# A change to a kernel

A Trainium2 kernel in raw Bass. Each change is traced through the code before it is run; then its result is given, and at the end why.

## The inputs

The reference program's inputs, by name, type and shape:

~~~text
L0_attn_x: float32 [8, 512, 128]
L0_attn_Wq: float32 [128, 128]
L0_attn_bq: float32 [128]
L0_attn_Wdown: float32 [128, 32]
L0_attn_bdown: float32 [32]
L0_attn_Wup: float32 [32, 256]
L0_attn_bup: float32 [256]
L0_attn_Wout: float32 [128, 128]
L0_attn_bout: float32 [128]
L0_ffn_w_gate: int32 [384, 128]
L0_ffn_w_up: int32 [384, 128]
L0_ffn_w_down: int32 [128, 384]
L1_attn_hormone_vectors: float32 [2, 64]
L1_attn_norm_w: float32 [128]
L1_attn_in_proj_w: float32 [128, 512]
L1_attn_conv_w: float32 [256, 4]
L1_attn_conv_b: float32 [256]
L1_attn_x_proj_w: float32 [256, 96]
L1_attn_dt_proj_w: float32 [64, 256]
L1_attn_dt_proj_b: float32 [256]
L1_attn_A_log: float32 [256, 16]
L1_attn_D: float32 [256]
L1_attn_out_proj_w: float32 [256, 128]
L1_ffn_Wg: float32 [128, 8]
L1_ffn_Ws1: float32 [128, 256]
L1_ffn_Ws3: float32 [128, 256]
L1_ffn_Ws2: float32 [256, 128]
L1_ffn_We1: float32 [8, 128, 256]
L1_ffn_We3: float32 [8, 128, 256]
L1_ffn_We2: float32 [8, 256, 128]
~~~

## The kernel

This version passes the check below. Parts that the changes do not touch are left out, as marked.

~~~python
from contextlib import ExitStack
import numpy as np
import concourse.bass as bass
from concourse import mybir
F32 = mybir.dt.float32
BF16 = mybir.dt.bfloat16
I32 = mybir.dt.int32
U32 = mybir.dt.uint32
ALU = mybir.AluOpType
ACT = mybir.ActivationFunctionType
AX = mybir.AxisListType
B, T, D = 8, 512, 128
TT = T // 128
HALF = TT // 2
H, DH = 16, 8
# ... lines 16 to 18 left out
DI, N = 256, 16
ST = DI // 128
GROUPS = DI * N // 128
CONV = 4
RDT = 64
E = 8
# ... lines 25 to 34 stand in the diff
        self.sem, self.per, self.by = sem, per, by
        self.start = 2 * per * by
    def at(self, b, n=None):
        n = self.per if n is None else n
        return (b + 1) * (self.per * self.by) + n * self.by
def constants():
# ... lines 41 to 48 left out
    ident = np.eye(128, dtype=np.float32)
# ... lines 50 to 71 left out
    route = np.concatenate([E - np.arange(E), 256 * np.arange(GT), up_to, np.arange(NTILE)]).astype(np.float32)
# ... lines 73 to 85 left out
def program(nc, io, out):
    with ExitStack() as ctx:
        def sem(name):
            return ctx.enter_context(nc.semaphore(name))
        def sb(name, shape, dt=F32):
            return ctx.enter_context(nc.sbuf_tensor(name, shape, dt))
        def internal(name, shape):
            return nc.dram_tensor(name, shape, F32, kind="Internal").ap()
        ident = sb("ident", [128, 128])
# ... lines 95 to 100 left out
        a_log = sb("a_log", [128, GROUPS])
        gather = sb("gather", [128, 4, 32])
        shared_w = sb("shared_w", [128, 3 * FF1])
        conv_b = vecs[:, 0:ST]
        dt_b = vecs[:, ST:2 * ST]
        d_skip = vecs[:, 2 * ST:3 * ST]
        w_loaded = sem("w_loaded")
        layer1_loads = [(win[:], io["win"]), (wx[:], io["wx"]), (wdt[:], io["wdt"]), (wo1[:], io["wo1"]), (vecs[:], io["vecs"]),
                        (a_log[:], io["a_log"]), (gather[:], io["c_gather"]), (shared_w[:], io["wmoe"][E])]
# ... lines 110 to 116 stand in the diff
        def hold(eng):
            eng.sem_inc(own_wait, 1)
        first = dict(
            spread=sb("spread", [96, 4, 128], BF16), a_neg=sb("a_neg", [128, GROUPS]), wtap=sb("wtap", [128, CONV, DI]),
            ht=sb("y_ht", [128, 2, CONV - 1 + T]), ur=sb("ur", [128, ST, T]), u0=sb("u0", [128, ST, T]))
# ... lines 122 to 128 stand in the diff
        with ExitStack() as left, ExitStack() as right:
            one = layer1(nc, ctx, left, right, io, moe, out, ident, w_loaded, len(layer1_loads), hold, first, w, banks, begin,
                         zero["done"])
            with nc.Block() as block:
                @block.sync
                def _(sp):
# ... lines 135 to 139 left out
                def _(pool):
# ... lines 141 to 145 left out
                def _(act):
# ... lines 147 to 151 left out
                def _(dve):
# ... lines 153 to 157 left out
                def _(pe):
# ... lines 159 to 162 left out
def layer0(nc, outer, left, right, io, moe, ident, norm_w, w_loaded, layer1_loads, hold, first, w, banks, begin):
    def sb(name, shape, dt=F32):
        return left.enter_context(nc.sbuf_tensor(name, shape, dt))
    def early(name, shape, dt=F32):
        return right.enter_context(nc.sbuf_tensor(name, shape, dt, side="right"))
    def count(name, per, by=1):
        return Count(outer.enter_context(nc.semaphore(name)), per, by)
    NX, NT, NV, NP = 4, 3, 3, 8
    position, tile_expert, rows, second = moe["position"], moe["tile_expert"], moe["slots"], moe["second"]
# ... lines 172 to 221 left out
    xt = sb("xt", [128, NT, T])
# ... lines 223 to 237 left out
    hid = sb("hid", [128, FT0, T])
    zeros = sb("zeros", [128, 4 * (D + 1)])
    prefer = route_c[:, 0:E]
    ramp = route_c[:, E:E + GT]
    up_to = route_c[:, E + GT:E + GT + E * E].rearrange("p (a b) -> p a b", a=E)
    tile_ramp = route_c[:, E + GT + E * E:]
    wg_i = qb[:, 0, 0, 0:FF0].bitcast(I32)
    wu_i = qb[:, 0, 1, 0:FF0].bitcast(I32)
    wd_i = qb[:, 0, 2, 0:FT0 * D].bitcast(I32)
# ... lines 247 to 253 stand in the diff
    small_loads = [(ident[:], "c_ident"), (wq[:], "wq"), (wdown[:], "wdown"), (wup[:], "wup"), (wout[:], "wout"),
                   (bq[:], "bq"), (bdown[:], "bdown"), (rope[:], "c_rope"),
# ... lines 256 to 274 left out
    turned = count("turned", 6)
# ... lines 276 to 297 left out
    gated = count("gated0", FT0)
    up_full = count("up_full0", FT0)
    hidden_done = count("hidden_done0", FT0)
    acc_full = count("acc_full0", 1)
# ... lines 302 to 314 left out
    route = count("route0", 32)
# ... lines 316 to 320 left out
    rq_d = nc.dram_tensor("rq_rows", (4, DH, 4, T), F32, kind="Internal").ap()
# ... lines 322 to 328 left out
    def sync(sp):
        start(sp, [*x_in, rq_out, *qb_in, stacked, xr_out, xt2_out, ht2_out])
        def begin_loads():
# ... lines 332 to 335 left out
            sp.dma_start(bout[:], io["bout"].to_broadcast([128, D])).then_inc(loaded0, 16)
            for b in (2, 3, 4):
                sp.dma_start(x[:, b - 1], x_d[b - 1]).then_inc(x_in[b - 1].sem, 16)
        def repeat_q(b):
            sp.wait_ge(turned.sem, turned.at(b, 3))
# ... lines 341 to 350 left out
            for i in range(4):
                sp.wait_ge(products.sem, products.at(b - 1, i + 1))
                hold(sp)
                rows = rq_d[i].rearrange("d c t -> d (c t)").unsqueeze(0).to_broadcast([H, DH, 4 * T])
                sp.dma_start(qb[:, i].rearrange("p c t -> p (c t)"), rows).then_inc(qb_in[i].sem, 16)
# ... lines 356 to 363 left out
        def load(b):
            sp.dma_start(x[:, (b - 1) % NX], x_d[b - 1]).then_inc(x_in[(b - 1) % NX].sem, 16)
        def store_pre(b):
            for ready, out_sem, to, tile in ((xr_done, xr_out, moe["xr"], xr), (xt2_copied, xt2_out, moe["xt"], xt2),
# ... lines 368 to 371 left out
        def clear(i):
            sp.wait_ge(made, MADE)
            hold(sp)
            for grp in range(2):
                to = moe["rows"][grp][CLEAR * i:CLEAR * i + CLEAR].rearrange("(p a r) c -> p a (r c)", p=128, r=4)
                sp.dma_start(to, zeros[:].unsqueeze(1).to_broadcast([128, CLEAR // 512, 4 * (D + 1)])).then_inc(zeroed, 16)
        def main(layer1):
# ... lines 379 to 382 left out
            sp.dma_start(wtap[:], io["taps"].unsqueeze(0).to_broadcast([128, CONV, DI])).then_inc(w_loaded, 16)
# ... lines 384 to 423 left out
    def gpsimd(pool):
# ... lines 425 to 453 left out
        def residual(b):
            pool.wait_ge(pre_done.sem, pre_done.at(b, 2))
            pool.wait_ge(xr_out.sem, xr_out.at(b - 1))
            nc.gpsimd.tensor_tensor(xr[:], x1[:, b % 2], rows[:, TT * (b - 1):TT * b, 0:D], ALU.add).then_inc(xr_done.sem, 1)
# ... lines 458 to 505 left out
    def scalar(act):
# ... lines 507 to 534 left out
        def gate(b, f):
            act.wait_ge(gate_full.sem, gate_full.at(b, f + 1))
            if f == 0:
                act.wait_ge(acc_full.sem, acc_full.at(b - 1))
            nc.scalar.activation(hid[:, f], p_a1[:], ACT.Silu, scale=1.0 / 127.0).then_inc(gated.sem, 1)
# ... lines 540 to 552 left out
        def main(layer1):
# ... lines 554 to 560 left out
            for b in range(1, B + 2):
                new, old, pre, last, after = b <= B, 1 < b, b > 2, b == B, b == B + 1
# ... lines 563 to 629 left out
    def vector(dve):
# ... lines 631 to 752 left out
        def choose(grp):
            done = lambda n: route.at(grp + 1, n)
            wide = lambda a: a.unsqueeze(2).to_broadcast([128, GT, E])
            def after(n):
# ... lines 757 to 791 left out
        def place(grp):
            done = lambda n: route.at(grp + 1, n)
            def after(n):
# ... lines 795 to 823 left out
        def main(layer1):
# ... lines 825 to 837 left out
            for b in range(1, B + 2):
                new, old, pre, after = b <= B, 1 < b, b > 2, b == B + 1
# ... lines 840 to 906 left out
    def tensor(pe):
# ... lines 908 to 961 left out
        def sum_exp(b):
            pe.wait_ge(exp_done.sem, exp_done.at(b))
            if b > 1:
                pe.wait_ge(gated.sem, gated.at(b - 1))
# ... lines 966 to 968 left out
        def spread_exp(b, n):
            e, c, j, pair, hh = head(n)
# ... lines 971 to 975 left out
            nc.tensor.matmul(p_eb[:, n % 2], over_d[:, hh], stack[:, j, pair], start=True, stop=True).then_inc(eb_full.sem, 1)
        def sum_values(b, e):
            pe.wait_ge(weighed.sem, weighed.at(b, 4 * e + 4))
            if e == 0:
# ... lines 980 to 982 left out
                if b == B - 1:
                    pe.wait_ge(route.sem, route.at(1, 26))
# ... lines 985 to 988 left out
        def ffn_gate(b, f):
            if f:
                pe.wait_ge(gated.sem, gated.at(b, f))
# ... lines 992 to 997 left out
            nc.tensor.matmul(p_a1[:], wg[:, bass.ts(f, 128)], xt[:, b % NT], start=True, stop=True).then_inc(gate_full.sem, 1)
        def ffn_up(b, f):
# ... lines 1000 to 1003 left out
            nc.tensor.matmul(p_a0[:], wu[:, bass.ts(f, 128)], xt[:, b % NT], start=True, stop=True).then_inc(up_full.sem, 1)
        def project_out(b):
# ... lines 1006 to 1012 left out
            ins.then_inc(acc_full.sem, 1)
# ... lines 1014 to 1028 left out
        def ranks(grp):
            pe.wait_ge(route.sem, route.at(grp + 1, 15))
            pe.wait_ge(eg_done.sem, eg_done.at(B - 2 if grp == 0 else B))
# ... lines 1032 to 1035 left out
            nc.tensor.matmul(p_acc[:, GT * E:GT * E + E], ones[:], mask_sum[:], start=True, stop=True).then_inc(ranked.sem, 1)
        def main(layer1):
# ... lines 1038 to 1046 left out
            for b in range(1, B + 2):
                new, old, pre, last, after = b <= B, 1 < b, b > 2, b == B, b == B + 1
# ... lines 1049 to 1153 left out
    done = dict(x1=x1_done, scored=scored, route=route, sent=sent, xr_out=xr_out, xt2_out=xt2_out, ht2_out=ht2_out)
    return dict(sync=sync, gpsimd=gpsimd, scalar=scalar, vector=vector, tensor=tensor, done=done)
def layer1(nc, outer, left, right, io, moe, out, ident, w_loaded, n_loads, hold, first, w, banks, begin, before):
    def sb(name, shape, dt=F32):
        return left.enter_context(nc.sbuf_tensor(name, shape, dt))
    def early(name, shape, dt=F32):
        return right.enter_context(nc.sbuf_tensor(name, shape, dt, side="right"))
# ... lines 1161 to 1169 stand in the diff
    AHEAD = 3
    BY_VECTOR = (3, 6, 9, 12, 15)
    SEG = GROUPS // ST
    shared, position, tile_expert, slots, second = w["shared"], moe["position"], moe["tile_expert"], moe["slots"], moe["second"]
    xt = early("y_xt", [128, 2, T])
# ... lines 1175 to 1191 left out
    spread, a_neg, ht, wtap, ur = (first[n] for n in ("spread", "a_neg", "ht", "wtap", "ur"))
    sz, b_rep, c_rep = ([early(f"{n}0", [128, *shape]), None] for n, shape in (("sz", [ST, T]), ("b_rep", [T]), ("c_rep", [T])))
# ... lines 1194 to 1210 stand in the diff
    ht_in = [count(f"ht_in{i}", 1, 16) for i in range(2)]
    bc_out = count("bc_out", 1, 16)
# ... lines 1213 to 1235 left out
    hc_done = count("hc_done", GROUPS // 2)
    hc_too = count("hc_too", len(BY_VECTOR))
    gathered = count("gathered", GROUPS // 4)
    y1_done = count("y1_done", ST)
    y_done = count("y_done", ST)
    acc_full = count("acc_full", ST)
    res_done = count("res_done", 1)
    g_full = count("g_full", 1)
    g_read = count("g_read", 1)
# ... lines 1245 to 1251 stand in the diff
    os_done = count("os_done", 1)
    os_out = [count(f"os_out{i}", 1, 16) for i in range(NO)]
# ... lines 1254 to 1256 left out
    stored = outer.enter_context(nc.semaphore("y_stored"))
    out_d = out.rearrange("b (t p) d -> b p t d", p=128)
# ... lines 1259 to 1273 stand in the diff
                          ([(7, 15 + 17 * n // 12) for n in range(12)] + [(8, 8 * n // 5) for n in range(20)],
                           ((5, 0), (6, 0), (5, 1), (6, 1), (8, 0), (7, 0), (8, 1), (7, 1)))):
# ... lines 1276 to 1280 left out
    def bank(b, n):
        return p_du[:, n - U0] if b == 1 and n in (U0, U1) else p_misc[:]
# ... lines 1283 to 1285 left out
    def sync(sp):
        start(sp, [*xt_in, *ht_in, bc_out, bc_in, *stacked, *dt_out, *decays_in, *wm_in, *xg_in, *os_out])
        def load_ht(b):
            sp.wait_ge(prep_full.sem, prep_full.at(b - 2, Z1))
            hold(sp)
# ... lines 1291 to 1321 stand in the diff
            if i == 0:
                if s:
# ... lines 1324 to 1342 left out
        def load_decays(b, q):
# ... lines 1344 to 1351 left out
            if n in (2, QS):
                for kk in range(2):
                    sp.wait_ge((before["sent"] if n == 2 else sent)[kk], 16 * GT)
# ... lines 1355 to 1357 left out
            rows = dt_d[b % 2, s, 8 * i:8 * i + 8].unsqueeze(1).to_broadcast([8, N, 4 * T])
            sp.dma_start(home(n), rows).then_inc(decays_in[quad(n)].sem, 16)
# ... lines 1360 to 1365 left out
        def repeat_bc(b, p):
# ... lines 1367 to 1372 left out
            for i, tile in enumerate((b_rep, c_rep)):
                rows = bc_d[N * i:N * i + N].unsqueeze(0).to_broadcast([128 // N, N, T])
                sp.dma_start(tile[p][:], rows).then_inc(bc_in.sem, 16)
# ... lines 1376 to 1381 left out
        def wait_tail():
            sp.wait_ge(before["route"].sem, before["route"].at(2))
# ... lines 1384 to 1387 left out
        def load_xr(i):
# ... lines 1389 to 1395 left out
            sp.dma_start(xr[:, these], moe["xr"][these].rearrange("b p t d -> p b (t d)")).then_inc(xr_in[i], 16)
        def batch(b, p, old, new, nxt, tail):
            for k in range(GROUPS):
                if tail:
# ... lines 1400 to 1411 stand in the diff
                    load_decays(b, (k + 10) // 4)
                if b == 4 and k == 30:
# ... lines 1414 to 1424 stand in the diff
                if nxt:
                    if k == 10:
# ... lines 1427 to 1439 left out
        def main(tail):
            sp.wait_ge(before["x1"].sem, before["x1"].at(B))
            hold(sp)
            load_decays(1, 2)
# ... lines 1444 to 1450 stand in the diff
        start(pool, [dt_step, hc_done, y_done])
        def steps(b, p, s):
# ... lines 1453 to 1455 left out
            nc.gpsimd.tensor_tensor(dtu[:, 0, s], ez[:, s], rz[:, s], ALU.add).then_inc(dt_step.sem, 1)
# ... lines 1457 to 1459 left out
            nc.gpsimd.tensor_tensor(dtu[:, 1, s], dtu[:, 0, s], u[p][:, s], ALU.mult).then_inc(dt_step.sem, 1)
        def times_c(b, p, i):
# ... lines 1462 to 1464 left out
            n = (GROUPS * (b - 1) + 2 * i) % NA
            nc.gpsimd.tensor_tensor(hs[:, n:n + 2], hs[:, n:n + 2], c_rep[p][:].unsqueeze(1).to_broadcast([128, 2, T]), ALU.mult)\
                .then_inc(hc_done.sem, 1)
# ... lines 1468 to 1476 stand in the diff
                hold(pool)
            if kk == 1 and t == 0:
                pool.wait_ge(sent[0], 16 * GT)
                nc.gpsimd.tensor_copy(slots[:, GT:2 * GT, D], second[:, 1]).then_inc(second_set, 1)
                pool.wait_ge(second_set, 1)
                hold(pool)
            nc.gpsimd.indirect_dma_start(moe["rows"][1], bass.IndirectOffsetOnAxis(ap=position[:, 1, kk, t:t + 1], axis=0),
                                         slots[:, GT + t], None).then_inc(sent[kk], 16)
        def fetch(b, kk, t):
            grp, i = divmod(b - 1, 4)
            if t == 0:
                if kk:
                    pool.wait_ge(brought[b - 1], 16 * TT)
# ... lines 1490 to 1496 stand in the diff
            nc.gpsimd.indirect_dma_start(xr[:, b - 1, t], None, moe["sums"][grp],
                                         bass.IndirectOffsetOnAxis(ap=position[:, grp, kk, TT * i + t:TT * i + t + 1], axis=0),
                                         compute_op=ALU.add).then_inc(brought[b - 1], 16)
        def batch(b, p, old, new, nxt, tail):
            q = 1 - p
            for k in range(GROUPS):
                if tail:
                    tail(k)
                turn = GROUPS * (b - 1) + k - 14
# ... lines 1506 to 1519 left out
        def main(tail):
            schedule(batch, tail)
            for kk in range(2):
                pool.wait_ge(before["sent"][kk], 16 * GT)
                pool.wait_ge(sent[kk], 16 * GT)
        return dict(steps=steps), main
    def scalar(act):
        start(act, [prep_free, z_done, u_done, sp_exp, sp_one, sp_ln, part1, part2, da_done, g_read, xg_copied, os_done])
        def copy_out(b, n, to, rows=slice(0, 128), func=ACT.Copy, **how):
            act.wait_ge(prep_full.sem, prep_full.at(b, n))
            nc.scalar.activation(to, bank(b, n)[rows, :], func, **how).then_inc(prep_free.sem, 1)
        def convolved(b, s):
            act.wait_ge(u_done.sem, u_done.at(b - 1, s + 1))
            copy_out(b, U0 + s, ur[:, s], func=ACT.Identity, bias=w["conv_b"][:, s:s + 1])
        def gated(b, s):
            act.wait_ge(z_done.sem, z_done.at(b - 1))
            copy_out(b, Z0 + s, zr[:, s])
        def silu_u(b, p):
            act.wait_ge(prep_free.sem, prep_free.at(b, U1))
            act.wait_ge(y1_done.sem, y1_done.at(b - 2))
            for s in range(ST):
                nc.scalar.activation(u[p][:, s], ur[:, s], ACT.Silu).then_inc(u_done.sem, 1)
        def silu_z(b, p):
            act.wait_ge(prep_free.sem, prep_free.at(b, Z1))
            act.wait_ge(y_done.sem, y_done.at(b - 2))
            nc.scalar.activation(sz[p][:], zr[:], ACT.Silu).then_inc(z_done.sem, 1)
# ... lines 1546 to 1548 left out
        def dt_in(b, s):
# ... lines 1550 to 1553 left out
            nc.scalar.activation(az[:, s], p_misc[:], ACT.Abs, bias=w["dt_b"][:, s:s + 1]).then_inc(prep_free.sem, 1)
# ... lines 1555 to 1559 left out
        def one_more(b):
            act.wait_ge(sp_exp.sem, sp_exp.at(b))
            act.wait_ge(part3.sem, part3.at(b - 1))
            nc.scalar.activation(wz, ez, ACT.Copy, bias=1.0).then_inc(sp_one.sem, 1)
# ... lines 1564 to 1566 left out
        def first_part(b, s):
            act.wait_ge(dt_step.sem, dt_step.at(b, 2 * s + 2))
            act.wait_ge(stacked[s].sem, stacked[s].at(b - 1))
            nc.scalar.activation(part[:, s, 0], dtu[:, 1, s], ACT.Copy).then_inc(part1.sem, 1)
        def second_part(b, s):
            act.wait_ge(rest1.sem, rest1.at(b, s + 1))
            nc.scalar.activation(part[:, s, 1], rest[:, s], ACT.Copy).then_inc(part2.sem, 1)
        def decay(b, k):
# ... lines 1575 to 1581 left out
            decay_of = home(n)[:, bass.ts(j, T)]
            nc.scalar.activation(decay_of, decay_of, ACT.Exp, scale=a_neg[:, g:g + 1]).then_inc(da_done.sem, 1)
# ... lines 1584 to 1599 stand in the diff
            q = 1 - p
            for k in range(GROUPS):
                if tail:
                    tail(k)
                if new and k + AHEAD < GROUPS:
# ... lines 1605 to 1623 stand in the diff
                    silu_u(b + 1, q)
# ... lines 1625 to 1627 left out
                if k in (11, 13):
# ... lines 1629 to 1636 stand in the diff
                if k in (21, 25):
                    second_part(b + 1, (k - 21) // 4)
        def main(tail):
            act.wait_ge(before["x1"].sem, before["x1"].at(B))
            schedule(batch, tail)
        return dict(ahead=AHEAD, convolved=convolved, gated=gated, silu_u=silu_u, silu_z=silu_z, copy_xd=copy_xd, dt_in=dt_in, exp_z=exp_z,
                    one_more=one_more, log_in=log_in, first_part=first_part, second_part=second_part, decay=decay), main
    def vector(dve):
        start(dve, [sp_step, rest1, part3, dbu_done, scanned, hc_too, y1_done, half_done, res_done])
        def softplus_cut(b):
            dve.wait_ge(sp_one.sem, sp_one.at(b))
            nc.vector.scalar_tensor_tensor(ez, wz, -1.0, ez, ALU.add, ALU.subtract).then_inc(sp_step.sem, 1)
# ... lines 1649 to 1660 left out
        def inject(b, p, k):
# ... lines 1662 to 1664 left out
            nc.vector.tensor_tensor(p_du[:, k % 2], p_du[:, k % 2], b_rep[p][:], ALU.mult).then_inc(dbu_done.sem, 1)
        def scan(b, k):
# ... lines 1667 to 1670 left out
            if n >= NA and n % 4 == 0:
                dve.wait_ge(gathered.sem, gathered.at(b, k // 4 - 2) if k >= 8 else gathered.at(b - 1, GROUPS // 4 - 2 + k // 4))
            nc.vector.tensor_tensor_scan(hs[:, n % NA], home(8 * (b - 1) + k // 4)[:, bass.ts(j, T)], p_du[:, k % 2],
                                         0.0, ALU.mult, ALU.add).then_inc(scanned.sem, 1)
        def times_c(p, i):
            dve.wait_ge(scanned.sem, scanned.at(B, 2 * i + 2))
            n = (GROUPS * (B - 1) + 2 * i) % NA
            nc.vector.tensor_tensor(hs[:, n:n + 2], hs[:, n:n + 2], c_rep[p][:].unsqueeze(1).to_broadcast([128, 2, T]), ALU.mult)\
# ... lines 1679 to 1692 stand in the diff
            dve.wait_ge(xr_in[(b - 1) // 4], 16)
            if b == B:
                dve.wait_ge(brought[b - 1], 16 * 2 * TT)
            nc.vector.tensor_tensor(xr[:, b - 1], p_acc[:].rearrange("p (t d) -> p t d", t=TT), xr[:, b - 1], ALU.add)\
                .then_inc(res_done.sem, 1)
        def batch(b, p, old, new, nxt, tail):
            q = 1 - p
            for k in range(GROUPS):
                if new:
                    inject(b, p, k)
                    scan(b, k)
                if b == B and k % 2 and k // 2 in BY_VECTOR:
# ... lines 1705 to 1711 stand in the diff
                if old and k == 9:
                    result(b - 1)
                if new and k == 20:
# ... lines 1715 to 1728 left out
    def tensor(pe):
# ... lines 1730 to 1732 left out
        def project_u(b, n, taps):
            if taps[0] == 0:
                if n and b > 1:
                    free(b, U0)
                if n == 0:
                    free(b - 1, DT1)
                    pe.wait_ge(ht_in[b % 2].sem, ht_in[b % 2].at((b + 1) // 2))
            for k in taps:
                ins = nc.tensor.matmul(bank(b, U0 + n)[:, :], wtap[:, k, bass.ts(n, 128)], ht[:, b % 2, k:k + T], start=(k == 0), stop=(k == CONV - 1))
            if taps[-1] == CONV - 1:
                ins.then_inc(prep_full.sem, 1)
        def project_z(b, n):
            if n:
                free(b, Z0)
            else:
                free(b, U1)
            nc.tensor.matmul(p_misc[:], w["win"][:, bass.ts(ST + n, 128)], ht[:, b % 2, CONV - 1:], start=True, stop=True)\
                .then_inc(prep_full.sem, 1)
# ... lines 1751 to 1756 left out
        def dt_proj(b, s):
            free(b, XD + s)
            nc.tensor.matmul(p_misc[:], w["wdt"][:, bass.ts(s, 128)], xd[0:RDT], start=True, stop=True).then_inc(prep_full.sem, 1)
        def spread_du(b, k):
# ... lines 1761 to 1763 left out
            pe.wait_ge(scanned.sem, scanned.at(b, k - 1) if k >= 2 else scanned.at(b - 1, GROUPS - 1 + k))
            nc.tensor.matmul(p_du[:, k % 2], spread[:, i], block_in[:, (2 * b + s) % NB, j], start=True, stop=True).then_inc(du_full.sem, 1)
        def gather_y(b, q):
# ... lines 1767 to 1774 left out
            for k in range(4 * q, 4 * q + 4):
# ... lines 1776 to 1825 stand in the diff
                ins = nc.tensor.matmul(p_acc[:, bass.ts(t, D)], yt[:, s, bass.ts(t, 128)], w["wo1"][:, s], start=False, stop=(s == ST - 1 and t == TT - 1))
            ins.then_inc(acc_full.sem, 1)
        def batch(b, p, old, new, nxt, tail):
            q = 1 - p
            for k in range(GROUPS):
                if new and k + 1 < GROUPS:
                    spread_du(b, k + 1)
                if nxt and k + 1 == GROUPS:
# ... lines 1834 to 1858 stand in the diff
                if old and k == 3:
# ... lines 1860 to 1866 stand in the diff
            schedule(batch, tail)
        return dict(project_u=project_u, project_z=project_z, x_proj=x_proj, dt_proj=dt_proj), main
# ... lines 1869 to 1909 left out
def kernel(**inputs):
# ... lines 1911 to 1914 left out
    io = {n: nc.dram_tensor("in_" + n, v.shape, mybir.dt.from_np(v.dtype), kind="ExternalInput").ap() for n, v in arrays.items()}
# ... lines 1916 to 1918 left out
~~~

## The check

Each version is built for the chip and then run in the instruction-level simulator with its race detector on. The run must end, and the outputs must be finite and agree with the reference within bounds. A version can fail by a data race, a semaphore race, a deadlock, NaN or inf, wrong values, a read of memory that it has not written, or a refusal by the build. The simulator fills memory that was never written with NaN and refuses most reads of bytes that still belong to an earlier tile.

## Change 1, to the kernel above

~~~diff
--- before.py
+++ after.py
@@ -25,10 +25,11 @@
 FF1 = 256
 FT1 = FF1 // 128
 GT = 4 * TT
-NTILE = 4 * T * 2 // 256 + E
+NTILE = 4 * T * 2 // 256 + E - 1
+NPAIR = (NTILE + 1) // 2
 CLEARS = 4
-CLEAR = NTILE * 256 // CLEARS
-TILES = 8
+CLEAR = NPAIR * 512 // CLEARS
+PAIRS = 4
 EPS = 1e-5
 class Count:
     def __init__(self, sem, per, by=1):
@@ -110,7 +111,7 @@
         moe = dict(
             slots=sb("slots", [128, B * TT, D + 1]), second=sb("second", [128, 2, GT]),
             position=sb("position", [128, 2, 2, GT], U32), tile_expert=sb("tile_expert", [128, 2, NTILE], I32),
-            rows=[internal(f"moe_rows{i}", (NTILE * 256, D + 1)) for i in range(2)],
+            rows=[internal(f"moe_rows{i}", (NPAIR * 512, D + 1)) for i in range(2)],
             sums=[internal(f"moe_sums{i}", (NTILE * 256, D)) for i in range(2)],
             xr=internal("moe_xr", (B, 128, TT, D)), xt=internal("moe_xt", (B, 128, T)), ht=internal("moe_ht", (B, 128, T)))
         own_wait = sem("own_wait")
@@ -122,7 +123,7 @@
         begin = dict(begun=sem("begun"), negated=sem("negated"), tapped=sem("tapped"))
         w = dict(win=win, wx=wx, wdt=wdt, wo1=wo1, conv_b=conv_b, dt_b=dt_b, d_skip=d_skip, a_log=a_log, gather=gather, shared=shared_w)
         banks = {n: ctx.enter_context(nc.psum_tensor(n, shape, F32)) for n, shape in
-                 (("p_s_du", [128, 2, T]), ("p_k_misc", [128, T]), ("p_acc_o", [128, T]), ("p_a0_g", [128, T]), ("p_a1_u", [128, T]),
+                 (("p_s_du", [128, 2, T]), ("p_k_misc", [128, T]), ("p_acc_o", [128, T]), ("p_a_gu", [128, 2, T]),
                   ("p_eb_y_acc", [128, 2, T]))}
         with ExitStack() as left, ExitStack() as right:
             zero = layer0(nc, ctx, left, right, io, moe, ident, norm_w[:, 0:1], w_loaded, layer1_loads, hold, first, w, banks, begin)
@@ -247,7 +248,8 @@
     over_d_f = qb[0:96, 0, 3, 0:256]
     not_below_f = qb[:, 0, 3, 256:384]
     spread_f = qb[0:96, 1, 0, :]
-    p_s, p_k, p_acc, p_a0, p_a1, p_eb = (banks[n] for n in ("p_s_du", "p_k_misc", "p_acc_o", "p_a0_g", "p_a1_u", "p_eb_y_acc"))
+    p_s, p_k, p_acc, p_a, p_eb = (banks[n] for n in ("p_s_du", "p_k_misc", "p_acc_o", "p_a_gu", "p_eb_y_acc"))
+    p_a0, p_a1 = p_a[:, 0], p_a[:, 1]
     spread, a_neg, wtap, ht = (first[n] for n in ("spread", "a_neg", "wtap", "ht"))
     loaded0 = outer.enter_context(nc.semaphore("loaded0"))
     setup = outer.enter_context(nc.semaphore("setup"))
@@ -1161,9 +1163,9 @@
     def count(name, per, by=1):
         return Count(outer.enter_context(nc.semaphore(name)), per, by)
     NA = 12
-    NR = 5
-    NX = 6
-    NO = 4
+    NR = 3
+    NX = 3
+    NO = 2
     NB = 3
     Q4 = 6
     QS = 30
@@ -1194,17 +1196,16 @@
     xr = sb("y_xr", [128, B, TT, D])
     decays[3] = xr[:, B // 2:].rearrange("p b t d -> p (b t d)")
     yt = sb("yt", [128, ST, T])
-    wm = sb("wm", [128, NR, 3 * FF1])
-    xg = sb("xg", [128, NX, 2, D + 1])
-    xgt = sb("xgt", [128, 2, 256])
+    wm = sb("wm", [128, NR, 2, 3 * FF1])
+    xg = sb("xg", [128, NX, 4, D + 1])
+    xgt = sb("xgt", [128, 2, 2, 256])
     hs = sb("hs", [128, NA, T])
-    y1 = sb("y1", [128, T])
     sg = sb("sg", [128, 2, T])
     hid = sb("y_hid", [128, 2, T])
-    os = sb("os", [128, NO, 2, D])
+    os = sb("os", [128, NO, 4, D])
     u = [first["u0"], sb("u1", [128, ST, T])]
     sz[1], b_rep[1], c_rep[1] = sb("sz1", [128, ST, T]), sb("b_rep1", [128, T]), sb("c_rep1", [128, T])
-    p_du, p_misc, p_o, p_g, p_u = (banks[n] for n in ("p_s_du", "p_k_misc", "p_acc_o", "p_a0_g", "p_a1_u"))
+    p_du, p_misc, p_o, p_gu = (banks[n] for n in ("p_s_du", "p_k_misc", "p_acc_o", "p_a_gu"))
     p_y, p_acc = banks["p_eb_y_acc"][:, 0], banks["p_eb_y_acc"][:, 1]
     xr_in = [outer.enter_context(nc.semaphore(f"xr_in{i}")) for i in range(2)]
     xt_in = [count(f"xt_in{i}", 1, 16) for i in range(2)]
@@ -1245,7 +1246,7 @@
     u_full = count("u_full", 1)
     half_done = count("half_done", 1)
     down_done = count("down_done", 1)
-    wm_in = [count(f"wm_in{i}", 1, 16) for i in range(NR)]
+    wm_in = [count(f"wm_in{i}", 2, 16) for i in range(NR)]
     xg_in = [count(f"xg_in{i}", 1, 16) for i in range(NX)]
     xg_turned = count("xg_turned", 1)
     xg_copied = count("xg_copied", 1)
@@ -1259,15 +1260,26 @@
     bc_d = nc.dram_tensor("bc", (2 * N, T), F32, kind="Internal").ap()
     dt_d = nc.dram_tensor("dt_rows", (2, ST, 32, 4 * T), F32, kind="Internal").ap()
     order = [(s, j, i) for s in range(ST) for i in range(4) for j in range(4)]
+    TURN, GATE = (9, 15, 21, 28), (4, 12, 18, 24, 30)
+    ROWS, WEIGHTS = (1, 6, 13, 21), (4, 10, 16, 22)
+    TAPS = {14: (0, (0,)), 16: (0, (1,)), 17: (0, (2, 3)), 20: (1, (0, 1)), 22: (1, (2,)), 23: (1, (3,))}
     plan = []
     for b in range(1, B + 1):
-        for m in range(FT1 + TILES):
-            tile = TILES * (b - 1) + m - FT1 if m >= FT1 else None
-            if tile is None or tile < 2 * NTILE:
-                plan.append((GROUPS * (b - 1) + 10 + m * GROUPS // (FT1 + TILES), b, m, tile, len(plan) + 1))
-    tile_unit = {tile: v for _, _, _, tile, v in plan if tile is not None}
-    def due(b, k, ahead):
-        return [unit[1:] for unit in plan if unit[0] == GROUPS * (b - 1) + k + ahead]
+        for m in range(1 + PAIRS):
+            pair = PAIRS * (b - 1) + m - 1 if m else None
+            if pair is None or pair < 2 * NPAIR:
+                plan.append((GROUPS * (b - 1) + GATE[m], b, pair, len(plan) + 1))
+    pair_unit = {pair: v for _, _, pair, v in plan if pair is not None}
+    shared_unit = {b: v for _, b, pair, v in plan if pair is None}
+    def due(b, k, after):
+        return [unit[1:] for unit in plan if unit[0] + after == GROUPS * (b - 1) + k]
+    def pair_at(b, k, slots):
+        pair = PAIRS * (b - 1) + slots.index(k) if k in slots else 2 * NPAIR
+        return [pair] if pair < 2 * NPAIR else []
+    def turned(pair):
+        return p_o if pair else p_gu[:, 0]
+    def size(pair):
+        return 1 if pair is not None and pair % NPAIR == NTILE // 2 else 2
     bring = {}
     for places, pairs in (([(4, 16 + 2 * n) for n in range(8)] + [(5, 1 + 5 * n // 2) for n in range(12)] + [(6, 1 + 5 * n // 2) for n in range(12)],
                            ((1, 0), (2, 0), (1, 1), (3, 0), (2, 1), (4, 0), (3, 1), (4, 1))),
@@ -1291,31 +1303,36 @@
             sp.dma_start(ht[:, b % 2, CONV - 1:], moe["ht"][b - 1]).then_inc(ht_in[b % 2].sem, 16)
         def load_xt(b):
             if b > 2:
-                sp.wait_ge(u_full.sem, u_full.at(next(v for _, c, m, _, v in plan if c == b - 2 and m == 1)))
+                sp.wait_ge(u_full.sem, u_full.at(shared_unit[b - 2]))
                 hold(sp)
             sp.dma_start(xt[:, b % 2], moe["xt"][b - 1]).then_inc(xt_in[b % 2].sem, 16)
         def load_rows(j):
-            grp, i = divmod(j, NTILE)
+            grp, i = divmod(j, NPAIR)
             if j >= NX:
                 sp.wait_ge(os_done.sem, os_done.at(j - NX + 1))
             if grp and i == 0:
                 for kk in range(2):
                     sp.wait_ge(sent[kk], 16 * GT)
             hold(sp)
-            sp.dma_start(xg[:, j % NX], moe["rows"][grp][256 * i:256 * i + 256].rearrange("(s p) c -> p s c", p=128)).then_inc(xg_in[j % NX].sem, 16)
+            n = size(j)
+            sp.dma_start(xg[:, j % NX, 0:2 * n], moe["rows"][grp][512 * i:512 * i + 256 * n].rearrange("(s p) c -> p s c", p=128))\
+                .then_inc(xg_in[j % NX].sem, 16)
         def load_weights(j):
-            grp, i = divmod(j, NTILE)
+            grp, i = divmod(j, NPAIR)
             r = j % NR
             if j >= NR:
-                sp.wait_ge(down_done.sem, down_done.at(tile_unit[j - NR]))
+                sp.wait_ge(down_done.sem, down_done.at(pair_unit[j - NR]))
                 hold(sp)
-            expert = sp.value_load(tile_expert[0:1, grp, i:i + 1], min_val=0, max_val=E)
-            sp.dma_start(wm[:, r], io["wmoe"][bass.ds(expert, 1)].rearrange("o p c -> p (o c)")).then_inc(wm_in[r].sem, 16)
-        def store_tile(j):
-            grp, i = divmod(j, NTILE)
+            for t in range(2):
+                e = 2 * i + min(t, size(j) - 1)
+                expert = sp.value_load(tile_expert[0:1, grp, e:e + 1], min_val=0, max_val=E)
+                sp.dma_start(wm[:, r, t], io["wmoe"][bass.ds(expert, 1)].rearrange("o p c -> p (o c)")).then_inc(wm_in[r].sem, 16)
+        def store_pair(j):
+            grp, i = divmod(j, NPAIR)
+            n = size(j)
             sp.wait_ge(os_done.sem, os_done.at(j + 1))
             hold(sp)
-            sp.dma_start(moe["sums"][grp][256 * i:256 * i + 256].rearrange("(s p) d -> p s d", p=128), os[:, j % NO])\
+            sp.dma_start(moe["sums"][grp][512 * i:512 * i + 256 * n].rearrange("(s p) d -> p s d", p=128), os[:, j % NO, 0:2 * n])\
                 .then_inc(os_out[j % NO].sem, 16)
         def stack(b, s, i):
             made = (part1, part2, part3)[i]
@@ -1400,12 +1417,10 @@
                     tail(k)
                     if k == 23:
                         load_xr(0)
-                for _, _, j, _ in due(b, k, 14):
-                    if j is not None:
-                        load_rows(j)
-                for _, _, j, _ in due(b, k, 12):
-                    if j is not None:
-                        load_weights(j)
+                for j in pair_at(b, k, ROWS):
+                    load_rows(j)
+                for j in pair_at(b, k, WEIGHTS):
+                    load_weights(j)
                 if b == 1 and k in (4, 8, 12, 15, 18):
                     load_decays(1, {4: 3, 8: 4, 12: 5, 15: 6, 18: 7}[k])
                 if 1 < b <= B and k % 4 == 2 and k < 20:
@@ -1414,11 +1429,11 @@
                     load_xr(1)
                 if nxt and k % 4 == 2 and k > 20:
                     load_decays(b + 1, (k - 22) // 4)
-                for _, _, j, _ in due(b, k, -4):
+                for _, j, _ in due(b, k, 11):
                     if j is not None:
-                        store_tile(j)
+                        store_pair(j)
                 if b + 2 <= B:
-                    if k == 4:
+                    if k == 0:
                         load_ht(b + 2)
                     if k == 12:
                         load_xt(b + 2)
@@ -1444,7 +1459,7 @@
             schedule(batch, tail)
             sp.wait_ge(stored, 16 * B)
             for i in range(NO):
-                sp.wait_ge(os_out[i].sem, os_out[i].at(2 * NTILE // NO))
+                sp.wait_ge(os_out[i].sem, os_out[i].at(2 * NPAIR // NO))
         return dict(load_ht=load_ht, load_xt=load_xt, store_bc=store_bc, repeat_bc=repeat_bc, store_dt=store_dt, load_decays=load_decays,
                     stack=stack), main
     def gpsimd(pool):
@@ -1468,9 +1483,8 @@
         def gate_y(b, p, s):
             pool.wait_ge(y1_done.sem, y1_done.at(b, s + 1))
             if s == 0:
-                pool.wait_ge(acc_full.sem, acc_full.at(b - 1))
                 pool.wait_ge(z_done.sem, z_done.at(b))
-            nc.gpsimd.tensor_tensor(yt[:, s], y1[:], sz[p][:, s], ALU.mult).then_inc(y_done.sem, 1)
+            nc.gpsimd.tensor_tensor(yt[:, s], yt[:, s], sz[p][:, s], ALU.mult).then_inc(y_done.sem, 1)
         def send(kk, t):
             if kk == 0 and t == 0:
                 pool.wait_ge(before["route"].sem, before["route"].at(2))
@@ -1490,7 +1504,7 @@
                 else:
                     pool.wait_ge(xr_in[grp], 16)
                     for n in range(NO):
-                        pool.wait_ge(os_out[n].sem, os_out[n].at((grp + 1) * NTILE // NO))
+                        pool.wait_ge(os_out[n].sem, os_out[n].at((grp + 1) * NPAIR // NO))
                     if b < B:
                         pool.wait_ge(res_done.sem, res_done.at(b))
                 hold(pool)
@@ -1584,16 +1598,18 @@
         def copy_xg(j):
             act.wait_ge(xg_turned.sem, xg_turned.at(j + 1))
             if j >= 2:
-                act.wait_ge(u_full.sem, u_full.at(tile_unit[j - 2]))
-            nc.scalar.activation(xgt[:, j % 2], p_g[:, 0:256], ACT.Copy).then_inc(xg_copied.sem, 1)
-        def gate(v):
+                act.wait_ge(u_full.sem, u_full.at(pair_unit[j - 2]))
+            n = size(j)
+            nc.scalar.activation(xgt[:, j % 2, 0:n], turned(j)[:, 0:256 * n].rearrange("p (t r) -> p t r", t=n), ACT.Copy).then_inc(xg_copied.sem, 1)
+        def gate(v, j):
             act.wait_ge(g_full.sem, g_full.at(v))
-            act.wait_ge(half_done.sem, half_done.at(v - 2))
-            nc.scalar.activation(sg[:, v % 2], p_g[:], ACT.Silu).then_inc(g_read.sem, 1)
+            act.wait_ge(half_done.sem, half_done.at(v - 1))
+            n = size(j)
+            nc.scalar.activation(sg[:, 0:n], p_gu[:, 0:n], ACT.Silu).then_inc(g_read.sem, 1)
         def weigh(v, j):
             act.wait_ge(down_done.sem, down_done.at(v))
             act.wait_ge(os_out[j % NO].sem, os_out[j % NO].at(j // NO))
-            for i in range(2):
+            for i in range(2 * size(j)):
                 ins = nc.scalar.activation(os[:, j % NO, i], p_o[:, bass.ts(i, 128)], ACT.Copy, scale=xg[:, j % NX, i, D:D + 1])
             ins.then_inc(os_done.sem, 1)
         def batch(b, p, old, new, nxt, tail):
@@ -1605,19 +1621,19 @@
                     decay(b, k + AHEAD)
                 if nxt and k + AHEAD >= GROUPS:
                     decay(b + 1, k + AHEAD - GROUPS)
-                for _, _, j, v in due(b, k, 7):
-                    if j is not None:
-                        copy_xg(j)
-                for _, _, j, v in due(b, k, 6):
-                    gate(v)
-                for _, _, j, v in due(b, k, -1):
+                for j in pair_at(b, k - 1, TURN):
+                    copy_xg(j)
+                if k != 13:
+                    for _, j, v in due(b, k, 1) + (due(b, k, 2) if k == 14 else []):
+                        gate(v, j)
+                for _, j, v in due(b, k, 8):
                     if j is not None:
                         weigh(v, j)
                 if b + 2 <= B:
-                    if k in (24, 26):
-                        convolved(b + 2, (k - 24) // 2)
-                    if k in (28, 30):
-                        gated(b + 2, (k - 28) // 2)
+                    if k in (18, 24):
+                        convolved(b + 2, (k - 18) // 6)
+                    if k in (27, 30):
+                        gated(b + 2, (k - 27) // 3)
                 if not nxt:
                     continue
                 if k == 5:
@@ -1629,8 +1645,8 @@
                     dt_in(b + 1, (k - 11) // 2)
                 if k == 13:
                     exp_z(b + 1)
+                    one_more(b + 1)
                 if k == 14:
-                    one_more(b + 1)
                     log_in(b + 1)
                 if k in (19, 23):
                     first_part(b + 1, (k - 19) // 4)
@@ -1679,14 +1695,15 @@
                 .then_inc(hc_too.sem, 1)
         def skip(b, p, s):
             dve.wait_ge(gathered.sem, gathered.at(b, 4 * s + 4))
-            dve.wait_ge(y_done.sem, y_done.at(b, s) if s else y_done.at(b - 1))
-            nc.vector.scalar_tensor_tensor(y1[:], u[p][:, s], w["d_skip"][:, s:s + 1], p_y[:], ALU.mult, ALU.add)\
+            dve.wait_ge(acc_full.sem, acc_full.at(b - 1, s + 1))
+            nc.vector.scalar_tensor_tensor(yt[:, s], u[p][:, s], w["d_skip"][:, s:s + 1], p_y[:], ALU.mult, ALU.add)\
                 .then_inc(y1_done.sem, 1)
         def half(v, j):
             dve.wait_ge(g_read.sem, g_read.at(v))
             dve.wait_ge(u_full.sem, u_full.at(v))
-            dve.wait_ge(down_done.sem, down_done.at(v - 2))
-            nc.vector.scalar_tensor_tensor(hid[:, v % 2], p_u[:], 1.0 / 3.0 if j is None else 1.0, sg[:, v % 2], ALU.mult, ALU.mult)\
+            dve.wait_ge(down_done.sem, down_done.at(v - 1))
+            n = size(j)
+            nc.vector.scalar_tensor_tensor(hid[:, 0:n], p_gu[:, 0:n], 1.0 / 3.0 if j is None else 1.0, sg[:, 0:n], ALU.mult, ALU.mult)\
                 .then_inc(half_done.sem, 1)
         def result(b):
             dve.wait_ge(acc_full.sem, acc_full.at(b))
@@ -1705,7 +1722,7 @@
                     times_c(p, k // 2)
                 if tail:
                     tail(k)
-                for _, _, j, v in due(b, k, 4):
+                for _, j, v in due(b, k, 4):
                     half(v, j)
                 if old and k == 4:
                     skip(b - 1, q, 1)
@@ -1776,50 +1793,63 @@
                 s, j, i = order[k]
                 ins = nc.tensor.matmul(p_y[32 * j:32 * j + 32], w["gather"][:, i], hs[:, (GROUPS * (b - 1) + k) % NA], start=(i == 0), stop=(i == 3))
             ins.then_inc(gathered.sem, 1)
-        def turn_tile(v, j):
+        def turn_pair(j):
             pe.wait_ge(xg_in[j % NX].sem, xg_in[j % NX].at(j // NX + 1))
-            pe.wait_ge(g_read.sem, g_read.at(v - 1))
-            for i in range(2):
-                ins = nc.tensor.transpose(p_g[:, bass.ts(i, 128)], xg[:, j % NX, i, 0:D], ident[:])
+            if j == 0:
+                pe.wait_ge(half_done.sem, half_done.at(shared_unit[1]))
+            if j == 1:
+                pe.wait_ge(before["route"].sem, before["route"].at(2, 27))
+            if j % PAIRS == 1:
+                pe.wait_ge(xg_copied.sem, xg_copied.at(j))
+            pe.wait_ge(os_done.sem, os_done.at(j - 1 if j % PAIRS else j))
+            for i in range(2 * size(j)):
+                ins = nc.tensor.transpose(turned(j)[:, bass.ts(i, 128)], xg[:, j % NX, i, 0:D], ident[:])
             ins.then_inc(xg_turned.sem, 1)
-        def gate(v, b, m, j):
+        def gate(v, b, j, t):
             if j is None:
-                if m == 0:
+                if t == 0:
                     pe.wait_ge(xt_in[b % 2].sem, xt_in[b % 2].at((b + 1) // 2))
-                pe.wait_ge(g_read.sem, g_read.at(v - 1))
-                nc.tensor.matmul(p_g[:], shared[:, bass.ts(m, 128)], xt[:, b % 2], start=True, stop=True).then_inc(g_full.sem, 1)
-                return
-            pe.wait_ge(wm_in[j % NR].sem, wm_in[j % NR].at(j // NR + 1))
-            pe.wait_ge(xg_copied.sem, xg_copied.at(j + 1))
-            for f in range(FT1):
-                ins = nc.tensor.matmul(p_g[:, bass.ts(f, 256)], wm[:, j % NR, bass.ts(f, 128)], xgt[:, j % 2], start=True, stop=True)
-            ins.then_inc(g_full.sem, 1)
-        def up(v, b, m, j):
-            pe.wait_ge(half_done.sem, half_done.at(v - 1))
+                    pe.wait_ge(half_done.sem, half_done.at(v - 1))
+                ins = nc.tensor.matmul(p_gu[:, t], shared[:, bass.ts(t, 128)], xt[:, b % 2], start=True, stop=True)
+            elif t < size(j):
+                if t == 0:
+                    pe.wait_ge(wm_in[j % NR].sem, wm_in[j % NR].at(j // NR + 1))
+                    pe.wait_ge(xg_copied.sem, xg_copied.at(j + 1))
+                    pe.wait_ge(half_done.sem, half_done.at(v - 1))
+                for f in range(FT1):
+                    ins = nc.tensor.matmul(p_gu[:, t, bass.ts(f, 256)], wm[:, j % NR, t, bass.ts(f, 128)], xgt[:, j % 2, t], start=True, stop=True)
+            if t == size(j) - 1:
+                ins.then_inc(g_full.sem, 1)
+        def up(v, b, j, t):
+            if t == 0:
+                pe.wait_ge(g_read.sem, g_read.at(v))
             if j is None:
-                nc.tensor.matmul(p_u[:], shared[:, FF1 + 128 * m:FF1 + 128 * m + 128], xt[:, b % 2], start=True, stop=True)\
-                    .then_inc(u_full.sem, 1)
-                return
-            for f in range(FT1):
-                ins = nc.tensor.matmul(p_u[:, bass.ts(f, 256)], wm[:, j % NR, FF1 + 128 * f:FF1 + 128 * f + 128], xgt[:, j % 2],
-                                       start=True, stop=True)
-            ins.then_inc(u_full.sem, 1)
-        def down(v, b, m, j):
-            pe.wait_ge(half_done.sem, half_done.at(v))
+                ins = nc.tensor.matmul(p_gu[:, t], shared[:, FF1 + 128 * t:FF1 + 128 * t + 128], xt[:, b % 2], start=True, stop=True)
+            elif t < size(j):
+                for f in range(FT1):
+                    ins = nc.tensor.matmul(p_gu[:, t, bass.ts(f, 256)], wm[:, j % NR, t, FF1 + 128 * f:FF1 + 128 * f + 128], xgt[:, j % 2, t],
+                                           start=True, stop=True)
+            if t == size(j) - 1:
+                ins.then_inc(u_full.sem, 1)
+        def down(v, b, j, t):
+            if t == 0:
+                pe.wait_ge(half_done.sem, half_done.at(v))
             if j is None:
-                if m == 0:
+                if t == 0:
                     pe.wait_ge(res_done.sem, res_done.at(b - 1))
-                for t in range(TT):
-                    ins = nc.tensor.matmul(p_acc[:, bass.ts(t, D)], hid[:, v % 2, bass.ts(t, 128)],
-                                           shared[:, 2 * FF1 + 128 * m:2 * FF1 + 128 * m + 128], start=(m == 0 and t == 0), stop=False)
+                for i in range(TT):
+                    ins = nc.tensor.matmul(p_acc[:, bass.ts(i, D)], hid[:, t, bass.ts(i, 128)],
+                                           shared[:, 2 * FF1 + 128 * t:2 * FF1 + 128 * t + 128], start=(t == 0 and i == 0), stop=False)
+            elif t < size(j):
+                if t == 0:
+                    pe.wait_ge(os_done.sem, os_done.at(j))
+                    pe.wait_ge(xg_copied.sem, xg_copied.at(j + 1 if j % PAIRS == PAIRS - 1 else j + 2))
+                for i in range(2):
+                    for f in range(FT1):
+                        ins = nc.tensor.matmul(p_o[:, bass.ts(2 * t + i, 128)], hid[:, t, 256 * f + 128 * i:256 * f + 128 * i + 128],
+                                               wm[:, j % NR, t, 2 * FF1 + 128 * f:2 * FF1 + 128 * f + 128], start=(f == 0), stop=(f == FT1 - 1))
+            if t == size(j) - 1:
                 ins.then_inc(down_done.sem, 1)
-                return
-            pe.wait_ge(os_done.sem, os_done.at(j))
-            for i in range(2):
-                for f in range(FT1):
-                    ins = nc.tensor.matmul(p_o[:, bass.ts(i, 128)], hid[:, v % 2, 256 * f + 128 * i:256 * f + 128 * i + 128],
-                                           wm[:, j % NR, 2 * FF1 + 128 * f:2 * FF1 + 128 * f + 128], start=(f == 0), stop=(f == FT1 - 1))
-            ins.then_inc(down_done.sem, 1)
         def out_proj(b, s):
             pe.wait_ge(y_done.sem, y_done.at(b, s + 1))
             for t in range(TT):
@@ -1834,25 +1864,25 @@
                     spread_du(b + 1, 0)
                 if tail:
                     tail(k)
-                for _, m, j, v in due(b, k, 7):
-                    if j is not None:
-                        turn_tile(v, j)
-                for c, m, j, v in due(b, k, 6):
-                    gate(v, c, m, j)
-                if b + 2 <= B:
-                    if 22 <= k <= 25:
-                        project_u(b + 2, (k - 22) // 2, ((0, 1), (2, 3))[(k - 22) % 2])
-                    if k in (27, 29):
-                        project_z(b + 2, (k - 27) // 2)
                 if nxt:
                     if k == 8:
                         x_proj(b + 1, q)
                     if k in (10, 12):
                         dt_proj(b + 1, (k - 10) // 2)
-                for c, m, j, v in due(b, k, 5):
-                    up(v, c, m, j)
-                for c, m, j, v in due(b, k, 0):
-                    down(v, c, m, j)
+                for t in range(2):
+                    for c, j, v in due(b, k, t):
+                        gate(v, c, j, t)
+                    for c, j, v in due(b, k, 3 + t):
+                        up(v, c, j, t)
+                    for c, j, v in due(b, k, 6 + t):
+                        down(v, c, j, t)
+                for j in pair_at(b, k, TURN):
+                    turn_pair(j)
+                if b + 2 <= B:
+                    if k in TAPS:
+                        project_u(b + 2, *TAPS[k])
+                    if k in (26, 29):
+                        project_z(b + 2, (k - 26) // 3)
                 if new:
                     if k >= 7 and k % 4 == 3:
                         gather_y(b, (k - 7) // 4)
@@ -1860,7 +1890,7 @@
                     gather_y(b - 1, GROUPS // 4 - 1)
                 if old and k == 7:
                     out_proj(b - 1, 1)
-                if new and k == 24:
+                if new and k == 26:
                     out_proj(b, 0)
         def main(tail):
             spread_du(1, 0)
~~~

### Trace

1. The hunks in order.
 - Constants: NTILE 24→23, NPAIR, CLEAR, PAIRS=4.
 - `moe["rows"]` gets NPAIR*512 rows; `sums` stays at NTILE*256.
 - PSUM: `p_a0_g` and `p_a1_u` become `p_a_gu` [128,2,T]; layer 0 takes its halves.
 - Rings: NR=3, NX=3, NO=2. SBUF: wm, xg, xgt and os hold pairs; `y1` goes.
 - `wm_in` counts 2 per turn. The plan uses GATE, TURN, ROWS, WEIGHTS and TAPS.
 - SP: pair loads and stores; `load_ht` moves to k=0.
 - Pool: `gate_y` works in place on yt. The fetch wait uses NPAIR.
 - ACT: `copy_xg`, `gate`, `weigh`, earlier `convolved`/`gated`, `one_more` at 13.
 - DVE: `skip` into yt, `half` over two banks.
 - PE: `turn_pair`, two-step gate/up/down, prep moved earlier, `out_proj(b, 0)` at 26.

2. Is 23 tiles enough? There are 4*512*2 = 4096 assignments and 8 experts. The sum of ceilings is at most (4096+8*255)/256 = 23.97, so 23. NPAIR=12 and CLEAR=6144/4=1536, as before with 24*256/4; `p=128, r=4` leaves a=3=CLEAR//512. The clear covers all 6144 rows. The size-1 pair is 11 (23//2): its load ends at 5632+256=5888, and so does its store, exactly the rows of `sums`. Tile index e = 22+min(t,0) = 22 stays inside 23. Closed.

3. Plan. Pairs 0..23 fall in b=1..6, four each; b=7,8 have the shared unit alone, so 32 units. Slots: gate 12,18,24,30 (shared 4), up +3,+4, down +6,+7. ACT gate is at +1 (slot 0 at +2, since k=13 is skipped and `due(b, k, 2) if k == 14` picks GATE 12). `half` is at +4, weigh +8, store +11. Each unit is issued once per engine. For the size-1 pair all increments fire at t=0, and ACT/DVE use `0:n`.

4. `p_gu` hazards. Gate writes wait `half_done.at(v - 1)`, the last reader of both banks. `up` waits `g_read.at(v)`, the Silu over both banks. `half` waits `u_full.at(v)`. sg is single now: ACT waits `half_done.at(v - 1)`. hid is single: DVE waits `down_done.at(v - 1)`. Every reader is fenced before its overwriter. DVE takes one PSUM input (`p_gu[:, 0:n]`) and sg from SBUF, within the PSUM page of the Trainium skill; the advanced-details page allows one instruction to read several banks.

5. `p_o` carries both transposes and down results. Sequence in one batch: turn0 at 9 (copy 10), turn1 15 (copy 16), down0 18-19 (weigh 20), turn2 21 (copy 22), down1 24-25 (weigh 26), turn3 28 (copy 29), down2 30-31 (weigh 0'), down3 4'-5' (weigh 6'), turn0' 9'.
 - turn1 needs copy0: `if j % PAIRS == 1` waits `xg_copied.at(j)`.
 - down0 needs copy1: `xg_copied.at(j + 2)`.
 - turn2 needs weigh0: `os_done.at(j - 1)` counts pairs up to j-2.
 - down1 needs copy2, turn3 needs weigh1, down2 needs copy3: the same forms.
 - down3 needs weigh2: `os_done.at(j)`.
 - turn0' needs weigh3: `j if j % PAIRS == 0`.
 At the end, pair 22 waits copy 24 of 24, which exists. All ordered.

6. Pair 0 and layer 0. `turned(0)` is `p_gu[:, 0]`, after `half_done.at(shared_unit[1])`; DVE issues that at k=8 and PE turns at 9. Pair 0's gate waits `xg_copied.at(1)`. Pair 1 is the first write to p_o, which layer 0 uses as p_acc; it waits `before["route"].at(2, 27)`. Could that hang at PE k=15? The DVE tail's placement is left out. In the earlier version the first tile's down hit p_o at k=16, ordered in the printed lines through the DVE half at k=12 and through scan 15, which `spread_du(1, 17)` waits for, and this implies the rank reads were issued before that scan; elsewhere 26 steps suffice to free p_acc. No cycle appears in printed lines.

7. Does any step wait forward? DVE half at GATE+4 waits PE's up t=1 in the same iteration. PE there first runs `spread_du(b, k + 1)`, which needs only scans through k-1, already issued. ACT gate at k=19 waits PE 19, whose scan 18 used a decay issued at ACT 15. ACT weigh at 20 waits down from PE 19; PE turn2 at 21 waits it. PE down2 at 30 waits copy3 from ACT 29, which waits turn3 from PE 28. No cycle.

8. Rings. xg: load slot0 k=1 waits weigh of j-3 (26 before); slot1 at 6 waits 0; slot2 at 13 waits 6; slot3 at 21 waits 20. wm: loads 4,10,16,22 wait downs at 25, 31, 5, 19. Two DMAs add 32, and PE waits (j//3+3)*32, the full total, so neither completion can stand in for the other. os: weigh j waits `os_out.at(j // NO)`, all earlier stores of that slot. Final value 12 per semaphore, 6 per group; pair 11 stores at b=4, k=9 before fetches from (4,16); pair 23 stores at b=7, k=9 before (7,15). xgt waits `u_full` of j-2.

9. Data. Transposed columns 128*i go to xgt t=i//2. gate/up fill `p_gu[:, t, 256f..]`, down reads `hid[:, t, 256f+128i..]` into column block 2t+i, and weigh scales block i with `xg[..., i, D]`. They agree. Each accumulation group finishes before the next starts in a bank. Shared down starts p_acc once (t=0,i=0); other columns find cleared bits, after `res_done.at(b - 1)`.

10. y1 removed. `skip` writes yt[:, s]; its last reader was out_proj(b-1, s), closed by `acc_full.at(b - 1, s + 1)`. Pool reads it after `y1_done.at(b, s + 1)` and PE after `y_done`. out_proj(b-1,0) was issued at k=26 of the batch before, ahead of the skip. sz is still guarded by `z_done`.

11. Prep moved. project_u(b+2, 0) at 14 waits `free` of DT1, which ACT's dt_in gives at 13. Taps 0; 1; 2,3 end at 17, ACT copies at 18. n=1 runs 20..23, copied at 24. z at 26 and 29, copied at 27 and 30. start only at tap 0, stop at tap 3; p_misc has no other writer between. ur reuse waits `u_done.at(b - 1, s + 1)`, whose silu_u is at k=5. `load_ht` at k=0 waits Z1 of the batch two back. silu_z's turn is left out, though the slot left for it lies ahead of the k=11 branch. one_more at 13 follows exp_z and waits `sp_exp`.

12. SBUF grows by 768 (wm) + 512 (xgt) - 512 (y1) floats, 3072 bytes; the total cannot be formed. hs and others shift over memory that layer 0's tail may still use in b=1; those lines are left out.

13. Weighing: no printed line gives a fault. The riskiest access is the transpose into p_o between two downs, closed by `os_done.at(j - 1 if j % PAIRS else j)` together with `xg_copied.at(...)` in `down`. The residue is the unseen overlap with layer 0's tail, a possible race or refusal. The forecast is a pass.

Verdict before the run: it passes the check (chance of passing: 75 in 100).

### Result

The version passed the check. It also gave the right result on a Trainium2 chip.

## Why change 1 passed

A near version failed with a data race:

~~~text
PsumBankConflict: PSUM bank conflict (core 0): PE WRITE(p_acc_o) and the earlier Activation READ(p_acc_o) both use PSUM bank 3, partitions 0-31, and nothing orders them: the earlier instruction is Activation instruction #212 and engine PE is only synchronized with Activation instructions through #208.
Prior Instruction I-3936 : ACT Activation out=[dt.float32@os_set+384:[[1024, 128], [1, 128]]] in=[dt.float32@p_acc_o_set+384:[[512, 128], [1, 128]], 0, dt.float32@xg_set+1547:[[1548, 128], [1, 1]], 0] func=ActivationFunctionType.Copy  update:S[os_done]++1
[cut]
~~~

From that version to this one:

~~~diff
--- before.py
+++ after.py
@@ -113,5 +113,5 @@
             position=sb("position", [128, 2, 2, GT], U32), tile_expert=sb("tile_expert", [128, 2, NTILE], I32),
             rows=[internal(f"moe_rows{i}", (NPAIR * 512, D + 1)) for i in range(2)],
-            sums=[internal(f"moe_sums{i}", (NPAIR * 512, D)) for i in range(2)],
+            sums=[internal(f"moe_sums{i}", (NTILE * 256, D)) for i in range(2)],
             xr=internal("moe_xr", (B, 128, TT, D)), xt=internal("moe_xt", (B, 128, T)), ht=internal("moe_ht", (B, 128, T)))
         own_wait = sem("own_wait")
@@ -1843,4 +1843,5 @@
             elif t < size(j):
                 if t == 0:
+                    pe.wait_ge(os_done.sem, os_done.at(j))
                     pe.wait_ge(xg_copied.sem, xg_copied.at(j + 1 if j % PAIRS == PAIRS - 1 else j + 2))
                 for i in range(2):
~~~

The tightest place is `p_o`, which takes both transposes and `down` results. `down` has `pe.wait_ge(os_done.sem, os_done.at(j))` before its first write. For a pair with `j % PAIRS == 3` this is the only printed wait that covers the scaling of pair j-1. Beside `half_done.at(v)`, its other wait is `xg_copied.at(j + 1)`. ACT issues that copy at k=29, but `weigh` of pair j-1 only at k=0 of the next batch. For the other three residues `at(j + 2)` reaches a copy that follows a transpose which already waited for the earlier `weigh`.

The near version lacks the `os_done` line. Its message names an ACT read of `p_acc_o_set+384` with scale `xg_set+1547`. Since 1547 = 2*516 + 515, this is block 3 of xg slot 2. `os_set+384` is os slot 0. With the residue this leaves pair 2 or 14, likely 2, with `down` of the next pair as the likely PE write.

PE was synchronized through #208, likely the decay issued before the four `weigh` activations. `spread_du(b, 5)` at k=4 needs scans 0 to 3, whose last decay ACT issues ahead of `weigh` at k=0.

The rule is in the message and the skill's PSUM page: two engines may not touch one bank and quadrant unordered.

The trace in hindsight. The forecast was right. Step 5 decided it: "down3 needs weigh2: `os_done.at(j)`" is exactly the line absent from the near version. Step 13 names a neighbouring access as riskiest, the transpose between two downs, rather than `down` of the fourth pair. 

Step 5's "All ordered" holds for the first pair of every batch too. `turned` gives `p_gu[:, 0]` for pair 0 alone, and that is why `turn_pair` waits for `half_done` only when `j == 0`. Pairs 4, 8 and so on are transposed into `p_o`, behind `os_done.at(j)`.

Steps 6, 11 and 12 leaned on left-out lines. The result settles the layer 0 overlap, the possible hang and the space doubt.

To carry over. When one PSUM bank alternates between transposes and matmul results, list for each residue of the loop which wait covers the last read. The last pair of a batch, with no transpose after it, can need its own wait.
